# A change to a kernel

A Trainium2 kernel in raw Bass. Each change is traced through the code before it is run; then its result is given, and at the end why.

## The inputs

From the reference program:

~~~python
kernel_name = 'mk_flamingo_gated_d4_seqx_r8_47ca67'
~~~

The reference program's inputs, by name, type and shape:

~~~text
x: float32 [64, 64, 256]
ctx_2048: float32 [64, 64, 256]
_lenS2: int32 [64]
g_xattn: float32 [4]
g_ffn: float32 [4]
L0_ffn_router_weight: float32 [16, 256]
L0_ffn_router_bias: float32 [16]
L0_ffn_gate_up_proj: float32 [16, 256, 512]
L0_ffn_gate_up_proj_bias: float32 [16, 512]
L0_ffn_down_proj: float32 [16, 256, 256]
L0_ffn_down_proj_bias: float32 [16, 256]
L1_ffn_w_gate_up: float32 [1408, 256]
L1_ffn_w_down: float32 [256, 704]
L1_ffn_norm_weight: float32 [256]
L2_xattn_context_lens: int32 [1]
L2_xattn_Wq: float32 [256, 256]
L2_xattn_bq: float32 [256]
L2_xattn_gq: float32 [256]
L2_xattn_Wk: float32 [256, 256]
L2_xattn_bk: float32 [256]
L2_xattn_gk: float32 [256]
L2_xattn_Wv: float32 [256, 256]
L2_xattn_bv: float32 [256]
L2_xattn_Wk_img: float32 [256, 256]
L2_xattn_bk_img: float32 [256]
L2_xattn_gk_img: float32 [256]
L2_xattn_Wv_img: float32 [256, 256]
L2_xattn_bv_img: float32 [256]
L2_xattn_Wo: float32 [256, 256]
L2_xattn_bo: float32 [256]
L2_ffn_w_router: float32 [256, 128]
L2_ffn_w_gate: float32 [256, 1024]
L2_ffn_w_up: float32 [256, 1024]
L2_ffn_w_down: float32 [128, 256]
L2_ffn_amplitudes: float32 [128, 8, 2]
L2_ffn_expert_scale: float32 [128]
L2_ffn_shared_w_gate: float32 [256, 256]
L2_ffn_shared_w_up: float32 [256, 256]
L2_ffn_shared_w_down: float32 [256, 256]
L3_xattn_w_q: float32 [256, 256]
L3_xattn_b_q: float32 [256]
L3_xattn_w_k: float32 [256, 256]
L3_xattn_b_k: float32 [256]
L3_xattn_w_v: float32 [256, 256]
L3_xattn_b_v: float32 [256]
L3_xattn_w_k_img: float32 [256, 256]
L3_xattn_b_k_img: float32 [256]
L3_xattn_w_v_img: float32 [256, 256]
L3_xattn_b_v_img: float32 [256]
L3_xattn_w_o: float32 [256, 256]
L3_xattn_b_o: float32 [256]
L3_xattn_g_q: float32 [256]
L3_xattn_g_k: float32 [256]
L3_xattn_g_k_img: float32 [256]
L3_ffn_Wg: float32 [256, 8]
L3_ffn_w1: float32 [8, 256, 1024]
L3_ffn_w2: float32 [8, 1024, 256]
~~~

## The kernel

This version passes the check below. Parts that the changes do not touch are left out, as marked.

~~~python
from contextlib import ExitStack
import concourse.bass as bass
from concourse import mybir
F32 = mybir.dt.float32
BF16 = mybir.dt.bfloat16
U32 = mybir.dt.uint32
I32 = mybir.dt.int32
ALU = mybir.AluOpType
ACT = mybir.ActivationFunctionType
AX_X = mybir.AxisListType.X
P = 128
BATCH, SEQ, DIM = 64, 64, 256
TILES = BATCH * SEQ // P
KC = DIM // P
# ... lines 15 to 43 left out
    def __init__(self, eng, sem, step=0, per=0, base=0):
        self.eng, self.sem, self.step, self.per, self.base, self.n = eng, sem, step, per, base, 0
# ... lines 46 to 67 left out
    def sem(self, name):
        handle = self.sems.enter_context(self.nc.semaphore(name))
        self.used.append(handle.num)
        return handle
# ... lines 72 to 86 left out
    loaded, made, made0, tanhed = (core.sem(n) for n in ("x_loaded", "const_made", "const_zeroed", "gates_tanhed"))
# ... lines 88 to 138 left out
def phase_project(core, name, E, result, weight_rows=None, weight_cols=None, bias=None, yT_all=None, squares=None):
    nc = core.nc
    w_loaded, bias_loaded, w_turned, w_ready = (core.sem(name + n) for n in ("_w", "_b", "_wt", "_wr"))
    y_ready, y_turned, staged, projected, taken, squared = (core.sem(name + n) for n in ("_y", "_yt", "_sg", "_pj", "_tk", "_sq"))
    stored = [core.sem(name + f"_st{u}") for u in range(2)]
    with ExitStack() as ctx:
# ... lines 145 to 149 left out
        junk = core.sb(ctx, name + "_junk", [P, E], F32)
        psT = core.ps(ctx, name + "_psT", [P, 2, 512])
        psR = core.ps(ctx, name + "_psR", [P, 2, 512])
        with nc.Block() as block:
# ... lines 154 to 170 left out
            def _(pe):
# ... lines 172 to 177 left out
                def step(s, v):
# ... lines 179 to 186 left out
                    if valid(t):
# ... lines 188 to 191 left out
                        ins.then_inc(projected, 1)
                pipelined(pe, step, -2, TILES, 4, 2)
            @block.scalar
            def _(act):
                def step(s, v):
                    t, u = s + 1, (v + 1) % 2
                    if valid(t):
                        act.wait_ge(y_turned, t + 1)
                        wait_count(act, projected, t - 1)
# ... lines 201 to 204 left out
                    if squares is not None and valid(t):
                        act.wait_ge(taken, t + 1)
                        wait_count(act, squared, t)
                        act.activation(junk[:, :], result[:, t, :], ACT.Square, accum_out=squares[:, bass.ds(t, 1)]).then_inc(squared, 1)
# ... lines 209 to 212 left out
            def _(dve):
# ... lines 214 to 219 left out
                def step(s, v):
# ... lines 221 to 226 left out
                    if valid(t):
                        dve.wait_ge(projected, t + 1)
# ... lines 229 to 234 left out
def phase_topk(core, name, E, K, lg_all, score_all, gate, kind, capacity=None):
# ... lines 236 to 238 left out
    with ExitStack() as ctx:
# ... lines 240 to 257 left out
        with nc.Block() as block:
# ... lines 259 to 283 left out
            def _(dve):
# ... lines 285 to 320 left out
                if capacity is not None:
# ... lines 322 to 340 left out
HEADS, HD = 8, 8
PAIRS = HEADS // 2
# ... lines 343 to 347 left out
def phase_split(core, name, src, pieces, l2norm):
# ... lines 349 to 354 left out
    loaded = [core.sem(f"{name}_ld{u}") for u in range(2)]
    stored = [core.sem(f"{name}_st{u}") for u in range(2)]
    made = core.sem(name + "_mk")
    n_store = PIECES * 2
    with ExitStack() as ctx:
# ... lines 360 to 371 left out
        with nc.Block() as block:
            @block.sync
            def _(sp):
                def load(i):
                    if i >= 2:
                        sp.wait_ge(p_ready, (i - 1) * PIECES)
                    sp.dma_start(z[:, i % 2, :, :], src[i * G:(i + 1) * G].rearrange("t p c -> p t c")).then_inc(loaded[i % 2], 16)
                if src is not None:
                    load(0)
                    load(1)
                for i in range(NG):
# ... lines 383 to 387 left out
                    if src is not None and i + 2 < NG:
                        load(i + 2)
# ... lines 390 to 452 left out
            def _(dve):
                for i in range(-1, NG):
                    u, nu = i % 2, (i + 1) % 2
                    back, ahead = i >= 0, i + 1 < NG
                    if ahead and src is None:
# ... lines 458 to 483 left out
def phase_context(core, ctx_tiles, ctxT_dram):
    nc = core.nc
    G = GROUP
    loaded = [core.sem(f"cx_loaded{g}") for g in range(TILES // G)]
    turned, copied, stored = (core.sem("cx_" + k) for k in ("turned", "copied", "stored"))
    with ExitStack() as ctx:
        cx = core.sb(ctx, "cx_in", [P, TILES, DIM], F32)
        ct = core.sb(ctx, "cx_ct", [P, TILES, KC, P], F32)
        psT = core.ps(ctx, "cx_ps", [P, 8, 512])
        with nc.Block() as block:
            @block.sync
            def _(sp):
                for g in range(TILES // G):
                    sp.dma_start(cx[:, g * G:(g + 1) * G, :], ctx_tiles[g * G:(g + 1) * G].rearrange("t p c -> p t c")).then_inc(loaded[g], 16)
                for g in range(TILES // G):
                    tiles = slice(g * G, (g + 1) * G)
                    sp.wait_ge(copied, (g + 1) * G)
                    sp.dma_start(ctxT_dram[tiles].rearrange("t p c -> p t c"),
                                 ct[:, tiles, :, :].rearrange("p t k c -> p t (k c)")).then_inc(stored, 16)
# ... lines 503 to 514 left out
            def _(dve):
                for t in range(TILES):
                    dve.wait_ge(turned, t + 1)
                    dve.tensor_copy(ct[:, t, :, :], psT[:, t % 8, 0:KC * P].rearrange("p (k c) -> p k c", k=KC)).then_inc(copied, 1)
def phase_attend(core, name, q_pieces, k_pieces, ctxT_dram, gate, scale, with_max):
# ... lines 520 to 524 left out
    KR = ROWS + 2 if with_max else ROWS
    PAIR = 2 * HEADS
    V = HD + 1
    LOADS = 4 * SLOTS
    S_BANKS = 3 if with_max else 6
    EXP_BUFS = HEADS + HEADS // 2
    qk_loaded = [core.sem(f"{n}_ql{m}") for m in range(BUFS)]
    ct_loaded = [core.sem(f"{n}_vl{m}") for m in range(2)]
    s_done = [core.sem(f"{n}_sd{b}") for b in range(2)]
    st_done = [core.sem(f"{n}_st{b}") for b in range(2)]
    shift_loaded = [core.sem(f"{n}_sl{m}") for m in range(2)]
    turned, ring_read, shift_ready, hi_done = (
        core.sem(n + k) for k in ("_tu", "_rr", "_sr", "_hi"))
    exp_done, pv_done, out_done, gathered, v_laid, made, cleared, gated, inverted, scaled, added, ones_set = (
        core.sem(n + k) for k in ("_ex", "_pv", "_ov", "_ga", "_la", "_mk", "_cl", "_gt", "_iv", "_sc", "_ad", "_on"))
    with ExitStack() as ctx:
        qa = core.sb(ctx, n + "_qa", [P, TB, HEADS, DIM], BF16)
        ka = core.sb(ctx, n + "_ka", [P, TB, HEADS, DIM], BF16)
        ctl = core.sb(ctx, n + "_ctl", [P, 2, 2, 2 * KC, 2, 4, HD], F32)
        vt = core.sb(ctx, n + "_vt", [P, 4, 2 * KC, 2, 4, 2 * V], F32)
        pt = core.sb(ctx, n + "_pt", [P, EXP_BUFS, 2, KC, DIM], F32)
        mx = core.sb(ctx, n + "_mx_sb", [P, 2, 2, HEADS, 2], F32)
# ... lines 547 to 551 left out
        psM = core.ps(ctx, n + "_psM", [P, 2, 2, 512]) if with_max else None
        psS = core.ps(ctx, n + "_psS", [P, S_BANKS, 512])
        psV = core.ps(ctx, n + "_psV", [P, 2, DIM])
        psN = None if with_max else core.ps(ctx, n + "_psN", [P, 2, DIM])
        def rows(b, count):
            return slice(HALF * b, HALF * b + count)
        def item(t, h):
            if t == 0:
                return h
            return t * (HEADS + 1) - 1 + h + (1 if h >= 2 else 0)
        def turn_item(t):
            if t + LEAD < TILES:
                return item(t + LEAD, 1) + 1
            return item(TILES - 1, HEADS - 1) + 1 + t + LEAD - TILES
        def unit(t, h, b):
            return t * PAIR + 2 * h + b
        def lump(t, b, g):
            return t * 4 + 2 * b + g
        def probs(t, h):
            return (t * HEADS + h) % EXP_BUFS
        with nc.Block() as block:
            @block.gpsimd
            def _(pool):
                pool.memset(vt[:, :, :, :, :, :], 0.0).then_inc(made, 1)
                pool.memset(pick[:, :, :, :, :], 0.0).then_inc(made, 1)
                pool.wait_ge(made, 2)
                for g in range(2):
                    pool.memset(vt[:, :, :, g, :, V * g + HD], 1.0).then_inc(made, 1)
                pool.affine_select(out=pick[:, 0, :, :, :], in_=pick[:, 0, :, :, :], compare_op=ALU.not_equal, fill=1.0, base=0,
                                   pattern=[[-V, 2], [-32, 4], [-1, HD]], channel_multiplier=1).then_inc(made, 1)
                pool.affine_select(out=pick[:, 1, :, :, :], in_=pick[:, 1, :, :, :], compare_op=ALU.not_equal, fill=1.0, base=-HD,
                                   pattern=[[-V, 2], [-32, 4], [0, HD]], channel_multiplier=1).then_inc(made, 1)
                pool.wait_ge(made, 6)
                def lay_values(t):
                    i = t // 2
                    pool.wait_ge(ct_loaded[i % 2], 16 * (i // 2 + 1))
                    if t >= 4:
                        pool.wait_ge(pv_done, lump(t - 4, 1, 1) + 1)
                    for g in range(2):
                        pool.tensor_copy(vt[:, t % 4, :, g, :, V * g:V * g + HD], ctl[:, i % 2, t % 2, :, g, :, :]).then_inc(v_laid, 1)
                def add_tile(t):
                    if with_max:
# ... lines 594 to 604 left out
            def load(eng, operand, s):
                m = s % BUFS
                if operand == "k" and s < BUFS:
                    eng.wait_ge(ones_set, s + 1)
                dst, src = (qa, q_pieces) if operand == "q" else (ka, k_pieces)
                for b in range(2):
                    for k, piece in enumerate(Q_SLOTS if operand == "q" else K_SLOTS):
                        at = HALF * b + HD * k
                        eng.dma_start(dst[at:at + HD, SLOT_TILES * m:SLOT_TILES * (m + 1), :, :].rearrange("r t h c -> r (t h) c"),
                                      src[piece, b, SLOT_TILES * s:SLOT_TILES * (s + 1)].rearrange("t (h d) c -> t h d c", d=HD)
                                      .rearrange("t h d c -> (t h) d c").rearrange("x d c -> d x c")).then_inc(qk_loaded[m], 16)
            @block.sync
            def _(sp):
                NS = TILES // SLOT_TILES
                def load_values(i):
                    if i >= 2:
                        sp.wait_ge(v_laid, 2 * (2 * (i - 2) + 2))
                    sp.dma_start(ctl[:, i % 2, :, :, :, :, :].rearrange("p t k g h d -> p t (k g h d)"),
                                 ctxT_dram[2 * i:2 * i + 2].rearrange("t p c -> p t c")).then_inc(ct_loaded[i % 2], 16)
# ... lines 624 to 630 left out
                load(sp, "q", 0)
                load_values(0)
                load(sp, "q", 1)
                load_values(1)
                if with_max:
                    shift(0)
                load(sp, "q", 2)
                load(sp, "k", 2)
                for t in range(TILES):
                    if with_max and t + 1 < TILES:
                        shift(t + 1)
                    s = t // 2 + 3
                    if s < NS:
                        if s >= BUFS:
                            last = SLOT_TILES * (s - BUFS) + SLOT_TILES - 1
                            for b in range(2):
                                sp.wait_ge(st_done[b], HEADS * (last + 1))
                        load(sp, "k" if t % 2 else "q", s)
                    if t % 2 == 0 and t // 2 + 2 < NS:
                        load_values(t // 2 + 2)
            @block.tensor
            def _(pe):
                def scores(t, h):
# ... lines 654 to 659 left out
                    for f in range(2):
                        for b in range(2):
                            ins = pe.matmul(psM[:, k % 2, b, f * DIM:(f + 1) * DIM], qa[rows(b, ROWS), t % TB, h, f * P:(f + 1) * P],
                                            ka[rows(b, ROWS), t % TB, h, :], start=True, stop=True, tile_position=(HALF * b, 0))
                            if f == 1:
                                ins.then_inc(s_done[b], 1)
                def scores_t(t, h):
                    if h == 0:
                        if with_max:
# ... lines 669 to 675 left out
                    for k in range(KC):
                        for b in range(2):
                            ins = pe.matmul(psS[:, (first + b) % S_BANKS, k * DIM:(k + 1) * DIM], ka[rows(b, KR), t % TB, h, k * P:(k + 1) * P],
                                            qa[rows(b, KR), t % TB, h, :], start=True, stop=True, tile_position=(HALF * b, 0))
                            if k == KC - 1:
                                ins.then_inc(st_done[b], 1)
                def values(t, b, g):
                    if b == 0 and g == 0:
                        pe.wait_ge(v_laid, 2 * t + 2)
                        if t >= 1:
                            pe.wait_ge(out_done, t)
                    pe.wait_ge(exp_done, unit(t, 4 * g + 3, b) + 1)
                    for k in range(KC):
                        for q in range(4):
                            ins = pe.matmul(psV[32 * q:32 * q + 2 * V, b, :], vt[:, t % 4, 2 * k + b, g, q, :], pt[:, probs(t, 4 * g + q), b, k, :],
                                            start=(g == 0 and k == 0), stop=(g == 1 and k == KC - 1), tile_position=(0, 32 * q))
                    ins.then_inc(pv_done, 1)
                def turn_max(t, bank):
                    pe.wait_ge(ring_read, item(t, HEADS - 1) + 1)
                    return pe.transpose(bank[0:2 * PAIR, 0:P], mx[:, t % 2, :, :, :].rearrange("p b h f -> p (b h f)"), core.ident[:, :])
                def gather(t, out):
                    pe.wait_ge(out_done, t + 1)
                    for d in range(2):
                        for b in range(2):
                            ins = pe.matmul(out[HALF * b:HALF * b + HALF, d * DIM:(d + 1) * DIM], pick[:, d, :, :, :].rearrange("p g q d -> p (g q d)"),
                                            ov[:, t % 2, b, :], start=True, stop=True, tile_position=(0, HALF * b))
# ... lines 702 to 713 left out
                if with_max:
                    for h in range(HEADS):
# ... lines 716 to 719 left out
                    for h in range(2, HEADS):
                        scores(1, h)
                for t in range(TILES):
                    for h in range(HEADS):
                        scores_t(t, h)
                        if t and 1 <= h <= 4:
                            values(t - 1, (h - 1) // 2, (h - 1) % 2)
                        if with_max:
                            if t + LEAD < TILES:
                                scores(t + LEAD, h)
                            if h == 1:
                                turn_and_gather(t)
                        elif t and h == 7:
                            if t >= 2:
                                pe.wait_ge(scaled, t - 1)
                            gather(t - 1, psN[:, :, :].rearrange("p d c -> p (d c)")).then_inc(gathered, 1)
                for b in range(2):
                    for g in range(2):
                        values(TILES - 1, b, g)
                if with_max:
                    turn_and_gather(TILES)
                    turn_and_gather(TILES + 1)
                else:
                    pe.wait_ge(scaled, TILES - 1)
                    gather(TILES - 1, psN[:, :, :].rearrange("p d c -> p (d c)")).then_inc(gathered, 1)
            @block.scalar
            def _(act):
                load(act, "k", 0)
                load(act, "k", 1)
                def copy_out(t):
                    act.wait_ge(pv_done, lump(t, 1, 1) + 1)
                    if t >= 2:
                        act.wait_ge(turned, t - 2 + LEAD + 2)
                    act.activation(ov[:, t % 2, :, :], psV[:, :, :], ACT.Copy).then_inc(out_done, 1)
                def probs_free(t, h, b):
                    before = t * HEADS + h - EXP_BUFS
                    if before >= 0:
                        act.wait_ge(pv_done, lump(before // HEADS, b, before % HEADS // 4) + 1)
                for t in range(TILES):
                    for h in range(HEADS):
                        if with_max:
                            for b in range(2):
                                act.wait_ge(st_done[b], HEADS * t + h + 1)
                                probs_free(t, h, b)
                                act.activation(pt[:, probs(t, h), b, :, :], psS[:, unit(t, h, b) % S_BANKS, :].rearrange("p (k c) -> p k c", k=KC),
                                               ACT.Exp, scale=scale).then_inc(exp_done, 1)
                        else:
                            for b in range(2):
                                act.wait_ge(st_done[b], HEADS * t + h + 1)
                            probs_free(t, h, 1)
                            first = unit(t, h, 0) % S_BANKS
                            act.activation(pt[:, probs(t, h), :, :, :], psS[:, first:first + 2, :].rearrange("p b (k c) -> p b k c", k=KC),
                                           ACT.Exp, scale=scale).then_inc(exp_done, 2)
                        if with_max and t and h == 5:
                            copy_out(t - 1)
                if with_max:
                    copy_out(TILES - 1)
            @block.vector
            def _(dve):
                def maxima(t, h):
                    k = item(t, h)
                    for b in range(2):
                        dve.wait_ge(s_done[b], HEADS * t + h + 1)
# ... lines 783 to 810 left out
                dve.memset(psV[:, :, :], 0.0).then_inc(cleared, 1)
                dve.wait_ge(made, 6)
                dve.tensor_scalar(pick[:, 0, :, :, :], pick[:, 0, :, :, :], gate, None, ALU.mult).then_inc(gated, 1)
                if with_max:
                    for h in range(HEADS):
# ... lines 816 to 819 left out
                    for h in range(2, HEADS):
                        maxima(1, h)
                    for t in range(TILES):
                        for h in range(HEADS):
# ... lines 824 to 829 left out
                else:
                    for t in range(TILES):
                        dve.wait_ge(pv_done, lump(t, 1, 1) + 1)
                        if t >= 2:
                            dve.wait_ge(gathered, t - 1)
                        dve.tensor_copy(ov[:, t % 2, :, :], psV[:, :, :]).then_inc(out_done, 1)
                        dve.wait_ge(gathered, t + 1)
                        divide(t, psN[:, 0, :], psN[:, 1, :], scaled)
def phase_turn_weights(core, name, pairs):
    nc = core.nc
    n = len(pairs)
    loaded, turned, copied, stored = (core.sem(name + k) for k in ("_l", "_t", "_c", "_s"))
    with ExitStack() as ctx:
# ... lines 843 to 845 left out
        with nc.Block() as block:
            @block.sync
            def _(sp):
                for m, (src, _) in enumerate(pairs):
                    sp.dma_start(w[:, m, :, :], src.rearrange("(o p) i -> p o i", p=P)).then_inc(loaded, 16)
                for m, (_, dst) in enumerate(pairs):
# ... lines 852 to 867 left out
CH = 16
CW = DIM // CH
CJ = 4
CV = CW + 1
class KeysValues:
    ITEMS = 2 * TILES
    KBD = KC * 2 * CJ * SEQ
    VBD = 2 * (CH // 2) * 2 * CV
    def __init__(self, core, ctx, name, room_a, room_b, ctxT_dram, weights, kbd_dram, vbd_dram):
        n = self.name = name
        self.core, self.ctxT, self.weights = core, ctxT_dram, weights
        self.kbd_dram, self.vbd_dram = kbd_dram, vbd_dram
        self.w = room_a[:, 0:4, :].rearrange("p (l k) o -> p l k o", l=2)
        self.b = room_a[:, 4:6, :]
        self.gain = room_a[:, 6, :].rearrange("p (l o) -> p l o", l=2)
        self.kn = room_a[:, 7, :].rearrange("p (u o) -> p u o", u=2)
# ... lines 884 to 891 stand in the diff
        self.rms = flat[:, 3328:3328 + self.ITEMS]
        self.mask = flat[:, 3456:3456 + CJ]
        self.psK = core.ps(ctx, n + "_psK", [P, 2, 512])
        self.psT = core.ps(ctx, n + "_psT", [P, 2, 512])
# ... lines 896 to 916 stand in the diff
            sp.wait_ge(self.keys_laid, i + 1)
# ... lines 918 to 925 stand in the diff
                store_keys(i - 2)
        store_keys(self.ITEMS - 2)
        store_keys(self.ITEMS - 1)
        for u in range(2):
            sp.wait_ge(self.k_stored[u], 16 * (self.ITEMS // 2))
            sp.wait_ge(self.v_stored[u], 16 * (self.ITEMS // 2))
    def gpsimd_setup(self, pool):
        pool.memset(self.vbd, 0.0).then_inc(self.made, 1)
        pool.memset(self.mask, 1.0).then_inc(self.made, 1)
        pool.wait_ge(self.made, 2)
        for u in range(2):
            v = self.vbd[:, u, :].rearrange("p (x h w) -> p x h w", h=2, w=CV)
# ... lines 938 to 943 left out
        pool.wait_ge(self.made, 8)
        for half in range(2):
            rows = self.mask[SEQ * half:SEQ * half + SEQ, :]
            pool.affine_select(out=rows, in_=rows, compare_op=ALU.is_ge, fill=0.0, base=CW - 1,
                               pattern=[[CW, CJ]], channel_multiplier=-1).then_inc(self.made, 1)
    def gpsimd(self, pool, tile):
        for i in (2 * tile, 2 * tile + 1):
            pool.wait_ge(self.based, i + 1)
            pool.tensor_tensor(self.rms[:, i:i + 1], self.base[:, i:i + 1], self.core.half[:, 0:1], ALU.pow).then_inc(self.powed, 1)
# ... lines 953 to 963 stand in the diff
            pe.wait_ge(self.normed, i + 1)
            if i >= 2:
# ... lines 966 to 970 left out
        for i in range(0, self.ITEMS, 2):
# ... lines 972 to 974 left out
                turn(i - 2)
                turn(i - 1)
# ... lines 977 to 989 stand in the diff
                for hh in range(2):
                    src = self.kv[SEQ * b:SEQ * b + SEQ, i % 4, DIM:2 * DIM].rearrange("p (a h w) -> p a h w", h=2, w=CW)[:, :, hh, :]
                    dst = self.vbd[SEQ * hh:SEQ * hh + SEQ, u, :].rearrange("p (b a h w) -> p b a h w", b=2, h=2, w=CV)
                    ins = act.activation(dst[:, b, :, hh, 0:CW], src, ACT.Copy)
            ins.then_inc(self.values_laid, 1)
    def vector_setup(self, dve):
        dve.wait_ge(self.w_loaded, 16 * 10)
        dve.wait_ge(self.made, 10)
    def bias(self, dve, i):
        layer, u = i // TILES, i % 2
        dve.wait_ge(self.projected, i + 1)
        if i >= 4:
            dve.wait_ge(self.values_laid, i - 3)
        dve.tensor_tensor(self.kv[:, i % 4, :], self.psK[:, u, :], self.b[:, layer, :], ALU.add).then_inc(self.biased, 1)
    def norm(self, dve, i):
        layer, u = i // TILES, i % 2
        dve.wait_ge(self.powed, i + 1)
        if i >= 2:
            dve.wait_ge(self.turned, i - 1)
        dve.scalar_tensor_tensor(out=self.kn[:, u, :], in0=self.kv[:, i % 4, 0:DIM], scalar=self.rms[:, i:i + 1], in1=self.gain[:, layer, :],
                                 op0=ALU.mult, op1=ALU.mult).then_inc(self.normed, 1)
    def lay(self, dve, i):
        u = i % 2
        dve.wait_ge(self.turned, i + 1)
        if i >= 2:
            dve.wait_ge(self.k_stored[u], 16 * (i // 2))
        src = self.psT[:, u, 0:DIM].rearrange("p (x a c) -> p x a c", a=1, c=SEQ).broadcast_to([P, 2 * KC, CJ, SEQ])
        mask = self.mask.rearrange("p (a j b) -> p a j b", a=1, b=1).broadcast_to([P, 2 * KC, CJ, SEQ])
        dve.tensor_tensor(self.kbd[:, u, :].rearrange("p (x j c) -> p x j c", j=CJ, c=SEQ), src, mask, ALU.mult).then_inc(self.keys_laid, 1)
# ... lines 1019 to 1045 stand in the diff
        core.sem(n + k) for k in ("qd", "qr", "qs", "qb", "qo", "qn", "qt", "qc"))
    s_done = [core.sem(f"{n}sd{r}") for r in range(2)]
# ... lines 1048 to 1054 stand in the diff
        wos = sb(ctx, n + "wo", [P, KC, DIM], F32)
        gains = sb(ctx, n + "gains", [P, 3, DIM], F32)
        kbd = sb(ctx, n + "kbd", [P, NK, KC, 2, CJ * SEQ], F32)
        vbd = sb(ctx, n + "vbd", [P, NK, 2, CH // 2, 2 * CV], F32)
        stats = sb(ctx, n + "st", [P, 2, 6], F32)
        vareps = sb(ctx, n + "ve", [P, TILES], F32)
        square = sb(ctx, n + "sqs", [P, TILES], F32)
        base = sb(ctx, n + "base", [P, TILES], F32)
# ... lines 1063 to 1066 left out
        junk = sb(ctx, n + "junk", [P, DIM], F32)
# ... lines 1068 to 1084 left out
        with nc.Block() as block:
            @block.sync
            def _(sp):
                sp.dma_start(wqs[:, :, :], wq.rearrange("(k p) o -> p k o", p=P)).then_inc(w_loaded, 16)
# ... lines 1089 to 1099 stand in the diff
                    t = s + 6
                    if ok(t):
# ... lines 1102 to 1106 left out
                    if ok(t):
                        pool.wait_ge(q_squared, t + 1)
                        pool.tensor_scalar(base[:, t:t + 1], square[:, t:t + 1], 1.0 / DIM, 1e-6, ALU.mult, ALU.add).then_inc(q_based, 1)
# ... lines 1110 to 1118 left out
            def _(pe):
# ... lines 1120 to 1148 left out
                        ins = pe.transpose(psT[:, 1, k * P:(k + 1) * P], qn[:, u, k * P:(k + 1) * P], core.ident[:, :])
                    ins.then_inc(q_turned, 1)
# ... lines 1151 to 1157 stand in the diff
                        for b in range(2):
                            for r in range(2):
                                rows = slice(SEQ * r, SEQ * r + SEQ)
                                ins = pe.matmul(psS[SEQ * b:SEQ * b + SEQ, r, k, :], qT[rows, u, k, SEQ * b:SEQ * b + SEQ],
                                                kbd[rows, m, k, b, :], start=True, stop=True, tile_position=(SEQ * r, SEQ * b))
                                if k == KC - 1 and b == 1:
                                    ins.then_inc(s_done[r], 1)
# ... lines 1165 to 1172 left out
                            ins = pe.transpose(psP[:, r, x, :], prob[:, u, h:h + 2, :].rearrange("p h c -> p (h c)"), core.ident[:, :])
                        ins.then_inc(p_turned, 1)
# ... lines 1175 to 1180 stand in the diff
                        for k in range(KC):
                            for j in range(2):
                                pair = 4 * k + 2 * r + j
                                for b in range(2):
                                    ins = pe.matmul(psO[SEQ * b:SEQ * b + SEQ, 2 * CV * pair:2 * CV * (pair + 1)], pT[:, u, 4 * r + 2 * k + j, SEQ * b:SEQ * b + SEQ],
                                                    vbd[:, m, b, pair, :], start=True, stop=True, tile_position=(0, SEQ * b))
                    ins.then_inc(pv_done, 1)
# ... lines 1188 to 1204 left out
                for s in range(-4, TILES + 3):
# ... lines 1206 to 1213 left out
                    if ok(s - 1):
                        values(s - 1)
# ... lines 1216 to 1222 left out
            def _(act):
                for s in range(-4, TILES + 3):
# ... lines 1225 to 1231 left out
                    if ok(t):
                        if t >= 2:
                            act.wait_ge(pv_done, t - 1)
# ... lines 1235 to 1242 left out
                    if ok(t):
# ... lines 1244 to 1246 left out
                        act.activation(junk[:, :], q[:, t % 2, :], ACT.Square, accum_out=square[:, t:t + 1]).then_inc(q_squared, 1)
                    t = s + 2
                    if ok(t):
                        act.wait_ge(q_turned, t + 1)
                        if t >= 2:
                            for r in range(2):
                                act.wait_ge(s_done[r], t - 1)
# ... lines 1254 to 1261 left out
            def _(dve):
# ... lines 1263 to 1271 left out
                for s in range(-6, TILES + 4):
# ... lines 1273 to 1287 left out
                    if ok(s + 1):
                        t = s + 1
                        for r in range(2):
                            dve.wait_ge(s_done[r], t + 1)
# ... lines 1292 to 1312 left out
                    if ok(s - 1):
                        t = s - 1
                        dve.wait_ge(pv_done, t + 1)
# ... lines 1316 to 1324 left out
def phase_bit_weights(core, gu_dram, down_dram, guT, downT, mu):
    nc = core.nc
    loaded, summed, total, chain, cut, turned, copied, made = (core.sem("bw_" + k) for k in ("l", "s", "t", "c", "q", "tr", "cp", "mk"))
    RG = 2 * F1 // P
    with ExitStack() as ctx:
        wg = core.sb(ctx, "bw_wg", [P, RG, DIM], F32)
        wd = core.sb(ctx, "bw_wd", [P, KC, F1], F32)
        junk = core.sb(ctx, "bw_junk", [P, RG, DIM], F32)
        tg = core.sb(ctx, "bw_tg", [P, RG, DIM], BF16)
        td = core.sb(ctx, "bw_td", [P, KC, F1], BF16)
        part = core.sb(ctx, "bw_part", [P, 2], F32)
# ... lines 1336 to 1340 left out
        with nc.Block() as block:
# ... lines 1342 to 1350 left out
            def _(act):
                act.wait_ge(loaded, 32)
                act.activation(junk[:, :, :], wg[:, :, :], ACT.Abs, accum_out=part[:, 0:1]).then_inc(summed, 1)
                act.wait_ge(summed, 1)
                act.activation(junk[:, 0:KC * F1 // DIM + 1, :].rearrange("p o i -> p (o i)")[:, 0:KC * F1],
                               wd[:, :, :].rearrange("p o i -> p (o i)"), ACT.Abs, accum_out=part[:, 1:2]).then_inc(summed, 1)
# ... lines 1357 to 1363 left out
            def _(pe):
                pe.wait_ge(summed, 2)
                pe.wait_ge(made, 2)
                pe.matmul(psA[:, 0:2], ones[:, :], part[:, :], start=True, stop=True).then_inc(total, 1)
# ... lines 1368 to 1394 left out
    loaded, based, powed, chain, quantised, turned, copied, made, maxed = (
        core.sem("bi_" + k) for k in ("l", "b", "p", "c", "q", "t", "cp", "mk", "mx"))
# ... lines 1397 to 1467 left out
    gu_done, relued, squared, u_read, maxed, quantised, turned, copied, down_done, added, chain, cubed, made = (
        core.sem(n + k) for k in ("gu", "re", "sq", "ur", "mx", "q", "t", "c", "d", "a", "ch", "cu", "mk"))
# ... lines 1470 to 1570 left out
    loaded, chain = core.sem(name + "_l"), core.sem(name + "_c")
# ... lines 1572 to 1591 left out
def phase_basis_ffn(core, yT_all, score_all, mix, w_gate, w_up, w_down, s_gate, s_up, s_down, gate):
    nc = core.nc
    K, I, E = 8, 128, 128
    n = "bs_"
    loaded = core.sem(n + "l")
    fetched = [core.sem(f"{n}f{u}") for u in range(2)]
    sc_ready, small_done, small_copied, c_done, c_ready = (core.sem(n + k) for k in ("scr", "sm", "smc", "cd", "cr"))
    g_done, u_done, s_done, tanhed, glued, mixed, m_turned, m_copied, down_done, added, chain, basised = (
        core.sem(n + k) for k in ("g", "u", "s", "th", "gl", "mx", "mt", "mc", "d", "a", "ch", "bb"))
    with ExitStack() as ctx:
# ... lines 1602 to 1621 left out
        with nc.Block() as block:
# ... lines 1623 to 1639 left out
            def _(pe):
                pe.wait_ge(loaded, 96)
                def step(s, v, half):
# ... lines 1643 to 1661 left out
                    if valid(t):
# ... lines 1663 to 1665 left out
                        ins.then_inc(s_done, 1)
# ... lines 1667 to 1687 left out
            def _(act):
                def step(s, v):
# ... lines 1690 to 1703 left out
                    if valid(t):
                        act.wait_ge(s_done, t + 1)
# ... lines 1706 to 1745 left out
def phase_slots(core, name, E, K, lg_all, weight, slot, gate, capacity=None, expert_of=None):
    nc = core.nc
    T = TILES
    all_experts = capacity is not None
    chain, found, exped, posed, ioted, tops, indices = (
        core.sem(name + k) for k in ("_ch", "_fd", "_ex", "_ps", "_io", "_tp", "_ix"))
    with ExitStack() as ctx:
# ... lines 1753 to 1766 left out
        before = sb(ctx, name + "_before", [P, P], F32)
# ... lines 1768 to 1776 left out
        with nc.Block() as block:
# ... lines 1778 to 1802 left out
            def _(dve):
# ... lines 1804 to 1833 left out
                if capacity is None:
# ... lines 1835 to 1847 left out
                if capacity is not None:
# ... lines 1849 to 1857 left out
                if capacity is not None:
# ... lines 1859 to 1861 left out
def phase_scatter(core, name, K, slot, rows_in, limit, prefetch, pairs=None, late=None):
# ... lines 1863 to 1865 left out
    with ExitStack() as ctx:
        y = core.sb(ctx, name + "_y", [P, 2, DIM], F32)
        index = [core.sb(ctx, f"{name}_i{u}", [P, K], U32) for u in range(2)]
        with nc.Block() as block:
            @block.sync
            def _(sp):
                if pairs is not None:
                    pairs.sync_start(sp)
                prefetch(sp)
                if pairs is not None:
                    pairs.sync(sp)
# ... lines 1877 to 1893 stand in the diff
            def _(pool):
                if pairs is not None:
                    pairs.gpsimd_setup(pool)
                pool.wait_ge(core.rows_zeroed, 16 * ZERO_DMAS)
                for t in range(TILES):
# ... lines 1899 to 1903 left out
                    if pairs is not None:
                        pairs.gpsimd(pool, t)
                for u in range(2):
                    pool.wait_ge(sent[u], 16 * K * (TILES // 2))
            if pairs is not None:
                @block.tensor
                def _(pe):
                    pairs.tensor(pe)
                @block.scalar
                def _(act):
                    pairs.scalar(act)
# ... lines 1915 to 1955 left out
    loaded = core.sem("e0_loaded")
# ... lines 1957 to 2117 left out
def phase_experts3(core, rows_in, rows_out, w1, w2, w1s, w2s, w_loaded):
    nc = core.nc
    E, F, D = 8, 1024, DIM
    R = 2 * P
# ... lines 2122 to 2128 left out
    with ExitStack() as ctx:
# ... lines 2130 to 2142 left out
        with nc.Block() as block:
# ... lines 2144 to 2156 left out
            def _(sp):
                def load(j, g):
                    i, u = j * NG + g, g % 2
                    wait_count(sp, x_turned, j * NG + (g - 1))
                    sp.dma_start(xin[:, u, :, :], rows_in[bass.ds(i * 2, 2)].rearrange("t p c -> p t c")
                                 if not isinstance(i, int) else rows_in[2 * i:2 * i + 2].rearrange("t p c -> p t c")).then_inc(fetched[u], 16)
# ... lines 2163 to 2170 left out
                def pair(j, last):
# ... lines 2172 to 2188 left out
            def _(pe):
# ... lines 2190 to 2218 left out
                def pair(j, last):
# ... lines 2220 to 2244 left out
def flamingo_decoder(nc, a, out):
# ... lines 2246 to 2248 left out
    ctxT = dram("ctxT", [TILES, P, DIM])
    yT = dram("yT", [TILES, P, DIM])
    turned = [dram(f"turned{k}", [DIM, DIM]) for k in range(4)]
    kbd = [dram(f"kbd{k}", [TILES, P, KeysValues.KBD]) for k in range(2)]
    vbd = [dram(f"vbd{k}", [TILES, P, KeysValues.VBD]) for k in range(2)]
# ... lines 2254 to 2259 left out
    with ExitStack() as ctx:
        core = Core(nc, ctx)
# ... lines 2262 to 2275 left out
        with ExitStack() as c:
# ... lines 2277 to 2283 left out
            with ExitStack() as c2:
                weights, prefetch, prefetch_bias = expert_weights0(core, c2, a["L0_ffn_gate_up_proj"], a["L0_ffn_gate_up_proj_bias"],
                                                    a["L0_ffn_down_proj"], a["L0_ffn_down_proj_bias"])
                with ExitStack() as c3:
                    pairs = KeysValues(core, c3, "kv", weights[2], weights[3], ctxT, key_weights, kbd, vbd)
# ... lines 2289 to 2364 left out
~~~

## The check

Each version is built for the chip and then run in the instruction-level simulator with its race detector on. The run must end, and the outputs must be finite and agree with the reference within bounds. A version can fail by a data race, a semaphore race, a deadlock, NaN or inf, wrong values, a read of memory that it has not written, or a refusal by the build. The simulator fills memory that was never written with NaN and refuses most reads of bytes that still belong to an earlier tile.

## Change 1, to the kernel above

~~~diff
--- before.py
+++ after.py
@@ -884,8 +884,8 @@
         self.kv = room_a[:, 8:12, :]
         self.kbd = room_a[:, 12:16, :].rearrange("p (u x) c -> p u (x c)", u=2)
         flat = room_b[:, :, :].rearrange("p e c -> p (e c)")
-        self.ct = flat[:, 1088:1600].rearrange("p (u k c) -> p u k c", u=2, k=KC)
-        self.junk = flat[:, 1600:1600 + DIM]
+        self.ct = flat[:, 1088:2112].rearrange("p (u k c) -> p u k c", u=4, k=KC)
+        self.junk = flat[:, 2112:2112 + DIM]
         self.vbd = flat[:, 0:2 * self.VBD].rearrange("p (u c) -> p u c", u=2)
         self.square = flat[:, 3072:3072 + self.ITEMS]
         self.base = flat[:, 3200:3200 + self.ITEMS]
@@ -896,21 +896,21 @@
         self.made, self.w_loaded, self.projected, self.biased, self.squared, self.based, self.powed = (
             core.sem(n + k) for k in ("_mk", "_wl", "_pj", "_bi", "_sq", "_bs", "_pw"))
         self.normed, self.turned, self.keys_laid, self.values_laid = (core.sem(n + k) for k in ("_nm", "_tu", "_kl", "_vl"))
-        self.loaded = [core.sem(f"{n}_ld{u}") for u in range(2)]
+        self.loaded = [core.sem(f"{n}_ld{u}") for u in range(4)]
         self.k_stored = [core.sem(f"{n}_ks{u}") for u in range(2)]
         self.v_stored = [core.sem(f"{n}_vs{u}") for u in range(2)]
     def load(self, sp, i):
-        if i >= 2:
-            sp.wait_ge(self.projected, i - 1)
-        sp.dma_start(self.ct[:, i % 2, :, :].rearrange("p k c -> p (k c)"), self.ctxT[i % TILES]).then_inc(self.loaded[i % 2], 16)
+        if i >= 4:
+            sp.wait_ge(self.projected, i - 3)
+        sp.dma_start(self.ct[:, i % 4, :, :].rearrange("p k c -> p (k c)"), self.ctxT[i % TILES]).then_inc(self.loaded[i % 4], 16)
     def sync_start(self, sp):
         for layer, (wk, wv, bk, bv, gk) in enumerate(self.weights):
             for m, (ww, bb) in enumerate(((wk, bk), (wv, bv))):
                 sp.dma_start(self.w[:, layer, :, m * DIM:(m + 1) * DIM], ww.rearrange("(k p) o -> p k o", p=P)).then_inc(self.w_loaded, 16)
                 sp.dma_start(self.b[:, layer, m * DIM:(m + 1) * DIM], bb.rearrange("(a n) -> a n", a=1).broadcast_to([P, DIM])).then_inc(self.w_loaded, 16)
             sp.dma_start(self.gain[:, layer, :], gk.rearrange("(a n) -> a n", a=1).broadcast_to([P, DIM])).then_inc(self.w_loaded, 16)
-        self.load(sp, 0)
-        self.load(sp, 1)
+        for i in range(4):
+            self.load(sp, i)
     def sync(self, sp):
         def store_keys(i):
             u = i % 2
@@ -918,8 +918,8 @@
             sp.dma_start(self.kbd_dram[i // TILES][i % TILES], self.kbd[:, u, :]).then_inc(self.k_stored[u], 16)
         for i in range(self.ITEMS):
             u = i % 2
-            if i + 2 < self.ITEMS:
-                self.load(sp, i + 2)
+            if i + 4 < self.ITEMS:
+                self.load(sp, i + 4)
             sp.wait_ge(self.values_laid, i + 1)
             sp.dma_start(self.vbd_dram[i // TILES][i % TILES], self.vbd[:, u, :]).then_inc(self.v_stored[u], 16)
             if i >= 2:
@@ -953,11 +953,11 @@
     def tensor(self, pe):
         def project(i):
             layer, u = i // TILES, i % 2
-            pe.wait_ge(self.loaded[u], 16 * (i // 2 + 1))
+            pe.wait_ge(self.loaded[i % 4], 16 * (i // 4 + 1))
             if i >= 2:
                 pe.wait_ge(self.biased, i - 1)
             for k in range(KC):
-                ins = pe.matmul(self.psK[:, u, :], self.ct[:, u, k, :], self.w[:, layer, k, :], start=(k == 0), stop=(k == KC - 1))
+                ins = pe.matmul(self.psK[:, u, :], self.ct[:, i % 4, k, :], self.w[:, layer, k, :], start=(k == 0), stop=(k == KC - 1))
             ins.then_inc(self.projected, 1)
         def turn(i):
             u = i % 2
@@ -977,13 +977,17 @@
         turn(self.ITEMS - 2)
         turn(self.ITEMS - 1)
     def scalar(self, act):
-        act.wait_ge(self.made, 10)
-        for i in range(self.ITEMS):
-            u = i % 2
+        def square(i):
             act.wait_ge(self.biased, i + 1)
             if i:
                 act.wait_ge(self.squared, i)
             act.activation(self.junk, self.kv[:, i % 4, 0:DIM], ACT.Square, accum_out=self.square[:, i:i + 1]).then_inc(self.squared, 1)
+        act.wait_ge(self.made, 10)
+        for i in range(self.ITEMS):
+            u = i % 2
+            if u == 0:
+                square(i)
+                square(i + 1)
             if i >= 2:
                 act.wait_ge(self.v_stored[u], 16 * (i // 2))
             for b in range(2):
@@ -1019,27 +1023,28 @@
     def root(self, dve, i):
         dve.wait_ge(self.squared, i + 1)
         dve.tensor_scalar(self.base[:, i:i + 1], self.square[:, i:i + 1], 1.0 / DIM, 1e-6, ALU.mult, ALU.add).then_inc(self.based, 1)
-    def vector(self, dve, tile):
-        pair = (2 * tile, 2 * tile + 1)
-        for i in pair:
+    def vector_front(self, dve, tile):
+        for i in (2 * tile, 2 * tile + 1):
             self.bias(dve, i)
-        for i in pair:
+    def vector_back(self, dve, tile):
+        if tile:
+            for i in (2 * tile - 2, 2 * tile - 1):
+                self.norm(dve, i)
+        for i in (2 * tile, 2 * tile + 1):
             self.root(dve, i)
         if tile:
-            self.finish(dve, tile - 1)
-    def finish(self, dve, tile):
-        pair = (2 * tile, 2 * tile + 1)
-        for i in pair:
+            for i in (2 * tile - 2, 2 * tile - 1):
+                self.lay(dve, i)
+    def vector_end(self, dve):
+        for i in (self.ITEMS - 2, self.ITEMS - 1):
             self.norm(dve, i)
-        for i in pair:
+        for i in (self.ITEMS - 2, self.ITEMS - 1):
             self.lay(dve, i)
-    def vector_end(self, dve):
-        self.finish(dve, TILES - 1)
 def phase_cross(core, name, kbd_dram, vbd_dram, wq, bq, gq, wo, bo, gate):
     nc = core.nc
     n = name + "_"
     XC = DIM // 2
-    NK = 3
+    NK = 4
     w_loaded, bias_scaled, bias_added = (core.sem(n + k) for k in ("wl", "bs", "ba"))
     surveyed, averaged, eased, rooted, y_ready, y_turned, y_copied = (core.sem(n + k) for k in ("sv", "av", "es", "rt", "yr", "yt", "yc"))
     q_done, q_ready, q_squared, q_based, q_rooted, q_normed, q_turned, q_copied = (
@@ -1048,7 +1053,8 @@
     maxed, shifted, exped, p_turned, p_copied, pv_done, inverted, o_ready = (
         core.sem(n + k) for k in ("mx", "sf", "ex", "pt", "pc", "pv", "iv", "or"))
     o_turned, o_copied, out_done, added = (core.sem(n + k) for k in ("ot", "oc", "od", "ad"))
-    kv_loaded = [core.sem(f"{n}kl{m}") for m in range(NK)]
+    k_loaded = [core.sem(f"{n}kl{m}") for m in range(NK)]
+    v_loaded = [core.sem(f"{n}vl{m}") for m in range(NK)]
     with ExitStack() as ctx:
         sb, ps = core.sb, core.ps
         wqs = sb(ctx, n + "wq", [P, KC, DIM], F32)
@@ -1089,11 +1095,19 @@
                 for m, v in enumerate((bq, gq, bo)):
                     sp.dma_start(gains[:, m, :], v.rearrange("(a n) -> a n", a=1).broadcast_to([P, DIM])).then_inc(w_loaded, 16)
                 sp.dma_start(wos[:, :, :], wo.rearrange("(k p) o -> p k o", p=P)).then_inc(w_loaded, 16)
+                def load_values(t):
+                    if t >= NK:
+                        sp.wait_ge(pv_done, t - NK + 1)
+                    sp.dma_start(vbd[:, t % NK, :, :, :].rearrange("p b a c -> p (b a c)"), vbd_dram[t]).then_inc(v_loaded[t % NK], 16)
                 for t in range(TILES):
                     if t >= NK:
-                        sp.wait_ge(pv_done, t - NK + 1)
-                    sp.dma_start(kbd[:, t % NK, :, :, :].rearrange("p k b c -> p (k b c)"), kbd_dram[t]).then_inc(kv_loaded[t % NK], 16)
-                    sp.dma_start(vbd[:, t % NK, :, :, :].rearrange("p b a c -> p (b a c)"), vbd_dram[t]).then_inc(kv_loaded[t % NK], 16)
+                        for r in range(2):
+                            sp.wait_ge(s_done[r], t - NK + 1)
+                    sp.dma_start(kbd[:, t % NK, :, :, :].rearrange("p k b c -> p (k b c)"), kbd_dram[t]).then_inc(k_loaded[t % NK], 16)
+                    if t >= 2:
+                        load_values(t - 2)
+                load_values(TILES - 2)
+                load_values(TILES - 1)
             @block.gpsimd
             def _(pool):
                 for s in range(-6, TILES + 1):
@@ -1151,7 +1165,7 @@
                 def scores(t):
                     u, m = t % 2, t % NK
                     pe.wait_ge(q_copied, t + 1)
-                    pe.wait_ge(kv_loaded[m], 32 * (t // NK + 1))
+                    pe.wait_ge(k_loaded[m], 16 * (t // NK + 1))
                     if t:
                         pe.wait_ge(shifted, t)
                     for k in range(KC):
@@ -1175,6 +1189,7 @@
                 def values(t):
                     u, m = t % 2, t % NK
                     pe.wait_ge(p_copied, 2 * t + 2)
+                    pe.wait_ge(v_loaded[m], 16 * (t // NK + 1))
                     if t:
                         pe.wait_ge(o_ready, t)
                     for r in range(2):
@@ -1877,17 +1892,23 @@
                     late(sp)
             @block.vector
             def _(dve):
-                if pairs is not None:
-                    pairs.vector_setup(dve)
-                for t in range(TILES):
+                def prepare(t):
                     u = t % 2
                     if t >= 2:
                         dve.wait_ge(sent[u], t // 2 * (16 * K))
                     dve.tensor_copy(index[u][:, :], slot[:, t, :])
                     dve.tensor_scalar(y[:, u, :], core.xs[:, t, :], core.mv[:, t, 0:1],
                                       core.rstd[:, t:t + 1], ALU.subtract, ALU.mult).then_inc(ready, 1)
+                prepare(0)
+                if pairs is not None:
+                    pairs.vector_setup(dve)
+                for t in range(TILES):
                     if pairs is not None:
-                        pairs.vector(dve, t)
+                        pairs.vector_front(dve, t)
+                    if t + 1 < TILES:
+                        prepare(t + 1)
+                    if pairs is not None:
+                        pairs.vector_back(dve, t)
                 if pairs is not None:
                     pairs.vector_end(dve)
             @block.gpsimd
~~~

### Trace

1. The hunks in order:
 - `ct` grows from `flat[:, 1088:1600]` to `1088:2112` (4 slots). `junk` moves to `2112:2368`.
 - `loaded` becomes 4 semaphores. `load` uses slot `i % 4` and waits `projected >= i - 3`. `sync_start` issues 4 loads.
 - `sync` loads `i + 4`. `project` reads `ct[:, i % 4]` after `loaded[i % 4]`.
 - `scalar` runs two squares, then two value layings.
 - `vector`/`finish` become `vector_front`, `vector_back` and a new `vector_end`.
 - `phase_cross`: NK 3→4. `kv_loaded` splits into `k_loaded` and `v_loaded`. The kbd reload waits `s_done`; vbd loads trail by two.
 - `scores` and `values` wait on their own semaphore.
 - `phase_scatter`: `prepare(t + 1)` runs between front and back, with `prepare(0)` ahead of the setup.

2. Layout of `flat`. VBD = 2·8·2·17 = 544, so `vbd` is 0:1088. New `ct` needs 4·2·128 = 1024 elements, 1088:2112. `junk` is 2112:2368. `square` is 3072:3136, `base` 3200:3264, `rms` 3328:3392, `mask` 3456:3460. Do any overlap? The assignments into `flat` are all visible (884 to 893) and are disjoint.

3. Ring of `ct`. Load 4 goes to slot 0 and waits `projected >= 1`, meaning item 0's matmuls are done. Load 63 goes to slot 3 and waits 60, meaning item 59. Project 0 waits `loaded[0] >= 16`; project 4 waits 32; project 63 waits `loaded[3] >= 256`, which is 16 loads of 16. Can two DMAs share one of these semaphores in flight? Load i+4 needs item i projected, and that projection already waited for its own 16. The Trainium skill's DMA page wants one semaphore per in-flight slot, and this is that. The loop issues loads 4..63 after the four initial ones, so all 64 exist.

4. Vector order for tile t: bias(2t), bias(2t+1), prepare(t+1), norm(2t-2), norm(2t-1), root(2t), root(2t+1), lay(2t-2), lay(2t-1).
 - Does bias(2t) overwrite a `kv` slot still in use? Its slot last held item 2t-4. The V half is covered by `values_laid >= 2t-3`. Square(2t-4) was awaited by its root in back(t-2). norm(2t-4) ran in back(t-1), and lay(2t-4) there waited `turned`, which follows `normed`, so it is complete. At t=2: slot 0, item 0, normed and laid in back(1).
 - Does norm(2t-2) see finished data? root(2t-2) in back(t-1) waited `squared`, which follows `biased`. `rms` is covered by `powed >= i + 1`. The same-engine read after write is therefore semaphore-ordered.
 - `kn[u]` reuse: norm(i) waits `turned >= i - 1`. `kbd[u]` reuse: lay waits `k_stored[u] >= 16 * (i // 2)`.
 - The end: back(31) handles items 60 and 61, and `vector_end` handles 62 and 63. Each item is treated once.

5. ScalarE. Square(i+1) waits `biased >= i + 2`, before values(i). Can that form a cycle? bias(i+1) waits `values_laid >= i - 2`, items up to i-3, which ScalarE laid in an earlier pair. Junk's write-after-write keeps `wait_ge(self.squared, i)`. values(i+1) reads `kv` after square(i+1)'s `biased` wait. Its `v_stored` wait concerns item i-1 and is unchanged. No cycle here.

6. Cycle through SP. At iteration i, SP waits `projected >= i+1` (the same threshold as before), `values_laid >= i+1`, and for i>=2 `keys_laid >= i-1`.
 - Take t=5: lay(8) needs kbd item 6 stored, which is SP iteration 8.
 - That iteration needs item 8 projected and values of item 8 laid. Values 8 need biases 8 and 9 (front(4)) and v item 6 stored at iteration 6.
 - Iterations 6 and 7 store keys 4 and 5, laid in back(3).
 - Then lay(9) needs iteration 9, which stores key 7; key 7 was laid in back(4).
 - lay(8) itself sits in back(5), later than all of these, so this closes.
 - The last items: lay(62) needs key 60 stored at SP iteration 62, after values of 62. Those wait on biases from front(31) and the store of value 60.

7. TensorE versus VectorE. project(2t) and (2t+1) need biases up to 2t-1, from front(t-1). The visible tail is `turn(i - 2)`, `turn(i - 1)`, so between pairs TensorE waits `normed` up to item i-1. Lines 972 to 974 are left out, so the project calls ahead of it are not printed. Before project(2t+2) the turns reach item 2t-1, normed in back(t). Front(t+1), which needs project(2t+2), comes after back(t). Neither blocks the other.

8. Scatter. `prepare(t + 1)` waits `sent` for scatter t-1 when t+1 >= 2. Pool's loop issues scatter t-1 after pairs' work for t-2, which needs `based` from back(t-2). That is already issued. At t=1, prepare(2) waits `sent[0] >= 16K`: scatter 0 needs only `ready` from prepare(0), plus row zeroing and Pool setup. Then norm(0), norm(1) need `powed` = 2, hence `based` = 2 from back(0). Closed. At t=31 no prepare is made, giving 32 in all. Does the early prepare overwrite a buffer in use? It writes slot (t+1)%2 while scatter t uses the other, and scatter t-1 was awaited. With `pairs` None the order reduces to prepares 0..31. `sent[u]` cannot run ahead, since scatter t+1 needs that prepare's `ready`.

9. `phase_cross` kbd. Iteration t>=4 waits both `s_done[r] >= t - 3`. That increment sits on the last k, b==1 matmul of each r, one per tile. The Trainium skill states that matmuls complete in program order, so every read of both row halves of slot t%4 by tile t-4 is over. t=4 waits 1; t=31 waits 28. `k_loaded[m] >= 16 * (t // 4 + 1)`: t=31 wants 128, from 8 loads. One load per semaphore is in flight, because scores(t-4) waited for the previous one.

10. vbd. `load_values(t)` waits `pv_done >= t - 3` for t>=4, covering the reader of slot t%4. Calls 0..29 run in the loop, with 30 and 31 after it. `values(t)` waits `v_loaded[m]`, 128 for t=31. Is any vbd read left unguarded? `values` is its only printed consumer and has the wait.
 Deadlock? Value load t is issued in SP iteration t+2, after waiting for scores(t-2). K load t+1 follows value load t-2, which waits pv of tile t-6. With `values(s - 1)` in step s, and VectorE wanting scores s+1 in the same step, TensorE needs k load s+1. That needs pv only up to tile s-6, and scores up to s-3. values(s-1) needs iteration s+1, the same thresholds. All are earlier steps.

11. Space and semaphores. kbd grows 4096 bytes and vbd 2176, 6272 per partition; other allocations are left out, so a total cannot be formed. Semaphores grow by 2 in `KeysValues` and 5 per `phase_cross`, and how phases release handles is left out. Names `kl{m}` and `vl{m}` do not clash with printed ones. The old `finish` and `vector` have no printed caller left. The local `square` does not shadow `self.square`.

12. Late loading into the borrowed rooms still follows `pairs.sync`, which ends on `k_stored` and `v_stored` for all items; these follow the last reads of `ct` and of the data behind them. Junk's last write precedes values_laid of 63 on the same in-order engine, and root(63) consumes `squared`, ahead of the last lay and its store.

13. No fault was found. The riskiest new access is the kbd reload after scores only, closed by `sp.wait_ge(s_done[r], t - NK + 1)` on both r. Next is the early `prepare`, closed by the `sent[u]` wait. The remaining doubt is the unseen space and semaphore totals. The forecast is a pass.

Verdict before the run: it passes the check (chance of passing: 88 in 100).

### Result

The version failed with a data race.

~~~text
RaceCondition: Serialization hazard (Pool instruction with Q7 core 0 reading SBUF partitions 64-79 then Pool instruction with Q7 core 4 reading SBUF partitions 64-79): the earlier instruction is Pool instruction #129 and engine Pool is only synchronized with Pool instructions through #127 when the current instruction issues; two Q7 cores both reading, or both writing, the same 16 SBUF partitions at the same time can corrupt data and hang the Pool engine (seen on trn2 hardware). Make the Pool engine wait for the earlier instruction's completion before it issues the current one.
Earlier instruction:
I-10179 :  PL TensorScalarAffineSelect out=[dt.float32@e0_bd_set+265600:[[4096, 64], [1, 4]]] in=[R[Pool_zero], dt.float32@e0_bd_set+265600:[[4096, 64], [1, 4]]] base=15 pattern=[[16, 4]] channel_multiplier=-1 compare_op=AluOpType.is_ge fill_value=nan  update:S[kv_mk]++1
Current instruction:
I-10184 :  PL DMACopy out=[dt.float32@rows_in_set:[[256, 18432], [1, 256]]] in=[dt.float32@sc0_y_set:[[512, 128], [1, 256]], dt.uint32@sc0_i0_set:[[4, 128], [1, 1]], R[Pool_val_18431_10182]] queue=qPoolDynamic mode=Copy oob_is_err=False cce_op=AluOpType.bypass single_packet=False ant_dge_precooked=False  update:S[sc0_s0]+=16
~~~

## Trying a fix

The earlier instruction, #129, is the last `affine_select` of `gpsimd_setup`: its `rows` start at partition 64, so Q7 core 0 reads partitions 64-79. The current one is an indirect scatter sending `sc0_y` by `sc0_i0`, likely scatter 0, whose Q7 core 4 reads those partitions. Pool is synchronized only through #127: `pool.wait_ge(self.made, 8)` counts neither of the last two mask selects. The old order ran `vector_setup`, with `dve.wait_ge(self.made, 10)`, before the first increment of `ready`, so Pool's wait on `ready` (likely in the left-out scatter lines) also covered both selects. The line `prepare(0)`, moved ahead of `vector_setup`, cut that path. A repair can make Pool itself wait for all ten increments. A wait ending `gpsimd_setup` does so and keeps the early `prepare(0)`. No other printed Pool work depended on that order.

~~~diff
--- before.py
+++ after.py
@@ -947,4 +947,5 @@
             pool.affine_select(out=rows, in_=rows, compare_op=ALU.is_ge, fill=0.0, base=CW - 1,
                                pattern=[[CW, CJ]], channel_multiplier=-1).then_inc(self.made, 1)
+        pool.wait_ge(self.made, 10)
     def gpsimd(self, pool, tile):
         for i in (2 * tile, 2 * tile + 1):
~~~

`made` reaches exactly 10: eight before the last two mask selects, then those two. Pool makes all ten itself, so the new wait cannot deadlock, and every scatter then follows both selects. The later `pow` instructions cover the partitions from 0, so their cores keep their native sixteen and already ran beside scatters in the old order. No space or semaphore is added. The remaining risk is a later fault that this one hid, in the deeper rings or in `phase_cross`; a pass is likely. Chance of passing: 89 in 100.

The patched version passed the check.

The run confirms that Pool's own wait for ten increments removes the reported hazard and that no second fault lay behind it in the simulator; the patched version was not run on a chip. The patch cures the fault and keeps every part of the change. It gives up only an overlap of the mask selects with the first scatter, which the passing kernel did not have either. Moving `prepare(0)` behind `pairs.vector_setup(dve)` should also mend it, provided that Pool waits for `ready` in the left-out scatter lines; that was not run.

## Why change 1 failed

The deciding rule, two Q7 cores on the same 16 partitions, comes from the message, which reports it from trn2 hardware. The Trainium skill's GPSIMD page adds that consecutive Pool instructions are no barrier between cores. Before the change, VectorE's wait in `vector_setup` could protect the scatter only through Pool's wait on `ready`, which stands in left-out lines; `rows_zeroed` says nothing about the mask. By the message, data can be corrupted or the Pool engine can hang on a chip.

The trace in hindsight. Step 8 went wrong. It wrote that "scatter 0 needs only `ready` from prepare(0), plus row zeroing and Pool setup", but never asked whether the setup's last selects had completed, and not only been issued, when the scatter issues. Only slot reuse and deadlock were tested for the moved `prepare(0)`; what the old `ready` carried with it was never asked.

Step 10 has a small slip. The value load for tile s-1 waits `pv_done` through tile s-5, not "the same thresholds" as s-6; the conclusion of no cycle still holds. Step 13's "No fault was found" falls with step 8. The counts in steps 2, 3, 6, 9 and 11 recount correctly.

To carry over. When a producer's signal is moved ahead of a wait on another engine, list what the consumer had learned through that wait. For Pool, check that its own earlier instructions on overlapping partitions are still awaited before a following DMA or compute instruction whose cores map differently.
